# A change to a kernel

A Trainium2 kernel in Tile for eight cores. Each change is traced through the code before it is run; then its result is given, and at the end why.

## The inputs

From the reference program:

~~~python
kernel_name = 'mk_decoder_postln_d1_seqx_r4_730def'
~~~

The reference program's inputs, by name, type and shape, before any split over the cores:

~~~text
x: bfloat16 [4, 512, 256]
ctx_768: bfloat16 [4, 1601, 192]
L0_attn_Wq: bfloat16 [256, 256]
L0_attn_Wk: bfloat16 [256, 256]
L0_attn_Wv: bfloat16 [256, 256]
L0_attn_Wo: bfloat16 [256, 256]
L0_attn_gamma: bfloat16 [16]
L0_attn_beta: bfloat16 [16]
L0_xattn_Wq: bfloat16 [256, 512]
L0_xattn_Wk: bfloat16 [192, 512]
L0_xattn_Wv: bfloat16 [192, 512]
L0_xattn_Wo: bfloat16 [512, 256]
L0_xattn_bo: bfloat16 [256]
L0_ffn_gate_w: bfloat16 [8, 256]
L0_ffn_w1: bfloat16 [8, 512, 256]
L0_ffn_w2: bfloat16 [8, 256, 512]
L0_ffn_w3: bfloat16 [8, 512, 256]
~~~

## The kernel

This version passes the check below. Parts that the changes do not touch are left out, as marked.

~~~python
import concourse.bass as bass
import concourse.tile as tile
from concourse import mybir
from concourse.kernels.custom_comms.mesh import tile_mesh_allgather_device
BF = mybir.dt.bfloat16
F16 = mybir.dt.float16
F32 = mybir.dt.float32
AF = mybir.ActivationFunctionType
ALU = mybir.AluOpType
AX = mybir.AxisListType
L = 1601
NKT = 13
LAT = {"PE": {"PE": 0.0, "ACT": 0.26, "DVE": 0.22, "POOL": 0.2},
       "ACT": {"PE": 0.2, "ACT": 0.12, "DVE": 0.15, "POOL": 0.15},
       "DVE": {"PE": 0.12, "ACT": 0.15, "DVE": 0.13, "POOL": 0.16},
       "POOL": {"PE": 0.12, "ACT": 0.15, "DVE": 0.13, "POOL": 0.12}}
class Buf:
    def __init__(self, pool):
        self.pool, self.users, self.tile, self.idx = pool, [], None, None
    def __getitem__(self, k):
        return self.tile[k]
class Op:
    pass
class Sched:
    def __init__(self, pools):
        self.pools, self.ops = pools, []
        self.wr, self.rd = {}, {}
    def buf(self, pool):
        return Buf(pool)
    cur = 0.0
    def op(self, eng, fn, r=(), w=(), bufs=(), ready=0.0, bias=0.0):
        o = Op()
        o.w = list(w)
        o.eng, o.fn, o.ready, o.bias = eng, fn, ready, bias + self.cur
        o.deps, o.bufs, o.i = set(), list(bufs), len(self.ops)
        for n in r:
            o.deps.update(self.wr.get(n, ()))
        for n in w:
            o.deps.update(self.rd.get(n, ()))
            o.deps.update(self.wr.get(n, ()))
        for n in r:
            self.rd.setdefault(n, set()).add(o.i)
        for n in w:
            if n.startswith("+"):
                self.wr.setdefault(n, set()).add(o.i)
            else:
                self.wr[n], self.rd[n] = {o.i}, set()
        for b in bufs:
            b.users.append(o.i)
        o.deps.discard(o.i)
        self.ops.append(o)
        return o
    def run(self, slack=0.2):
# ... lines 54 to 59 left out
        for o in reversed(ops):
            rank[o.i] = min(d for _, d in o.eng) + max([rank[s] + 0.18 for s in succ[o.i]], default=0.0)
        free = {"ALL": 0.0, "PE": 0.0, "ACT": 0.0, "DVE": 0.0, "POOL": 0.0}
        end, on, done = {}, {}, set()
        queue = {}
# ... lines 65 to 67 left out
        while todo:
            cand = []
            for i in todo:
                o = ops[i]
                if not o.deps <= done:
                    continue
                t0, ok = o.ready, True
                for b in o.bufs:
                    if b.idx is None:
# ... lines 77 to 89 left out
                for e, d in o.eng:
                    if e == "ALL":
                        t = max([t0, free["PE"], free["ACT"], free["DVE"], free["POOL"]] + [end[x] + 0.25 for x in o.deps])
                    else:
                        t = max([t0, free[e]] + [end[x] + LAT[on[x]][e] for x in o.deps])
                    if best is None or t + d < best[0] + best[2]:
                        best = (t, e, d)
                cand.append((best[0], best[1], best[2], i))
            if not cand:
# ... lines 99 to 101 left out
                print({p: [(b.idx, [ops[u].w for u in b.users if u not in done]) for b in q[-3:]] for p, q in queue.items()})
            tm, e, _, _ = min(cand, key=lambda c: (c[0], -(rank[c[3]] + ops[c[3]].bias)))
            t, e, d, i = max((c for c in cand if c[1] == e and c[0] <= tm + slack),
                             key=lambda c: (rank[c[3]] + ops[c[3]].bias, -c[3]))
# ... lines 106 to 108 left out
            o.start, o.e = t, e
            end[i], on[i] = t + d, ("PE" if e == "ALL" else e)
            for f in (("PE", "ACT", "DVE", "POOL") if e == "ALL" else (e,)):
                free[f] = t + d
            for b in o.bufs:
                if b.idx is None:
                    p = phys.get(b.pool, b.pool)
                    b.idx = len(queue.setdefault(p, []))
                    queue[p].append(b)
            todo.discard(i)
            done.add(i)
            order.append(o)
        for o in order:
            for b in o.bufs:
                if b.tile is None:
                    b.tile = self.pools[b.pool][1]()
            o.fn(o.e)
        return max(end.values())
BIAS = (0, 0, 0, 10, 15, -5, 15, 15, 0, 5, 0)
SLACK = 0.02
DEN_LO = 1e-25
DEN_HI = 1e30
def input_shard_spec():
    return {
        "x": (("core_a", "core_b"), None, None),
        "ctx_768": (("core_a", "core_b"), None, None),
    }
def kernel(tc, ins, outs):
    nc = tc.nc
    out = outs[0]
    x = ins["x"][0]
    ctx = ins["ctx_768"][0]
    with (
        tc.sbuf_pool(name="const", bufs=1) as cp,
        tc.sbuf_pool(name="work", bufs=2) as wp,
        tc.psum_pool(name="pav", bufs=2) as pav,
        tc.psum_pool(name="psl", bufs=2) as psl,
        tc.psum_pool(name="pmm", bufs=2) as pmm,
    ):
        pools = {
            "S": (2, lambda: psl.tile([128, 2, 512], F32, name="s")),
            "M": (2, lambda: pmm.tile([128, 512], F32, name="m")),
            "H": (2, lambda: pmm.tile([128, 1024], F16, name="m")),
            "AV": (2, lambda: pav.tile([128, 512], F32, name="av")),
            "p2": (6, lambda: wp.tile([128, 2, 512], BF, name="p2", bufs=6)),
            "th": (3, lambda: wp.tile([128, 512], F32, name="th", bufs=3)),
            "u": (3, lambda: wp.tile([128, 512], F32, name="u", bufs=3)),
            "g": (3, lambda: wp.tile([128, 4, 128], BF, name="g", bufs=3)),
            "gh": (4, lambda: wp.tile([128, 4, 128], BF, name="gh", bufs=4)),
            "r": (3, lambda: wp.tile([128, 256], F32, name="r", bufs=3)),
# ... lines 159 to 161 left out
        ident = cp.tile([128, 128], F16, name="ident")
# ... lines 163 to 165 left out
        cen = cp.tile([128, 8, 16], F16, name="cen")
# ... lines 167 to 172 left out
        wqkv = cp.tile([128, 3, 2, 256], BF, name="wqkv")
        xT = cp.tile([128, 2, 512], BF, name="xT")
        gb = cp.tile([2, 4, 32], BF, name="gb")
# ... lines 176 to 178 left out
        nc.sync.dma_start(out=wqkv[:, 1], in_=wsrc[1])
        nc.sync.dma_start(out=xT[:], in_=x, transpose=True)
        ctxa = cp.tile([128, 1, 1616], BF, name="ctxa")
        ctxb = cp.tile([128, 1, 1616], BF, name="ctxb")
        nc.vector.memset(ctxa[:, :, 1600:1616], 0.0)
        nc.vector.memset(ctxb[:, :, 1600:1616], 0.0)
        nc.sync.dma_start(out=ctxa[:, :, 0:1600], in_=ctx[0:1600, 0:128], transpose=True)
        nc.sync.dma_start(out=ctxb[:, :, 0:1600], in_=ctx[0:1600, 64:192], transpose=True)
        nc.sync.dma_start(out=wqkv[:, 2], in_=wsrc[2])
        woT = cp.tile([128, 2, 256], BF, name="woT")
        nc.sync.dma_start(out=woT[:], in_=ins["L0_attn_Wo"][:], transpose=True)
        w1T = cp.tile([128, 8, 2, 512], BF, name="w1T")
        w3T = cp.tile([128, 8, 2, 512], BF, name="w3T")
        w2T = cp.tile([128, 8, 4, 256], BF, name="w2T")
        for e in range(8):
            nc.sync.dma_start(out=w1T[:, e], in_=ins["L0_ffn_w1"][e], transpose=True)
            nc.sync.dma_start(out=w3T[:, e], in_=ins["L0_ffn_w3"][e], transpose=True)
            nc.sync.dma_start(out=w2T[:, e], in_=ins["L0_ffn_w2"][e], transpose=True)
        wk2 = cp.tile([128, 2, 512], BF, name="wk2")
        wv2 = cp.tile([128, 2, 512], BF, name="wv2")
# ... lines 199 to 216 left out
        xo = cp.tile([128, 2, 256], BF, name="xo")
# ... lines 218 to 220 left out
        wq2 = cp.tile([128, 2, 512], BF, name="wq2")
        nc.gpsimd.dma_start(out=wq2[:], in_=ins["L0_xattn_Wq"].rearrange("(c p) n -> p c n", p=128))
        wo2 = cp.tile([128, 4, 256], BF, name="wo2")
        nc.gpsimd.dma_start(out=wo2[:], in_=ins["L0_xattn_Wo"].rearrange("(c p) n -> p c n", p=128))
        bo = cp.tile([128, 256], BF, name="bo")
        nc.gpsimd.dma_start(out=bo[:], in_=ins["L0_xattn_bo"][:].partition_broadcast(128))
        gwn = cp.tile([8, 256], BF, name="gwn")
        nc.gpsimd.dma_start(out=gwn[:], in_=ins["L0_ffn_gate_w"][:])
        masks = cp.tile([128, 2, 64], F16, name="masks")
# ... lines 230 to 233 left out
        mask = cp.tile([128, 64], F16, name="mask")
        nc.vector.tensor_copy(out=mask[:], in_=masks[:, bass.ds(h_dve, 1)].rearrange("p o f -> p (o f)"))
        eps5 = cp.tile([128, 1], F32, name="eps5")
        nc.vector.memset(eps5[:], 1e-5)
        mhalf = cp.tile([128, 1], F32, name="mhalf")
        nc.vector.memset(mhalf[:], -0.5)
        ones32 = cp.tile([128, 128], F32, name="ones32")
        nc.vector.memset(ones32[:], 1.0 / 256)
        knp = cp.tile([128, 4, 16, 32], F16, name="knp")
        qnp = cp.tile([128, 2, 16, 32], F16, name="qnp")
        nc.vector.memset(knp[:, :, :, 16:32], 0.0)
        nc.vector.memset(qnp[:, :, :, 16:32], 0.0)
        v1 = cp.tile([128, 4, 16, 17], F16, name="v1")
        nc.vector.memset(v1[:, :, :, 16:17], 1.0)
        v2 = cp.tile([128, NKT, 8, 65], BF, name="v2")
        nc.gpsimd.memset(v2[:, :, :, 64:65], 1.0)
        zer = cp.tile([128, 512], BF, name="zer")
        nc.vector.memset(zer[:], 0.0)
        pA = [cp.tile([128, 2, 2, 256], F16, name=f"pA{i}") for i in range(4)]
        for t in pA:
            nc.gpsimd.memset(t[:, :, :, 0:64], 0.0)
        def acc_mm(o, lhsT, rhs):
            nc.tensor.matmul(o, lhsT=lhsT, rhs=rhs, start=False, stop=True, skip_group_check=True)
        PE = lambda d: [("PE", d)]
        ACT = lambda d: [("ACT", d)]
        DVE = lambda d: [("DVE", d)]
        POOL = lambda d: [("POOL", d)]
        def copy(e, out, in_):
            if e == "ACT":
                nc.scalar.copy(out=out, in_=in_)
            elif e == "DVE":
                nc.vector.tensor_copy(out=out, in_=in_)
            else:
                nc.gpsimd.tensor_copy(out=out, in_=in_)
        def eng(e):
            return nc.vector if e == "DVE" else nc.gpsimd
        def evac(n, out, in_, r=(), w=(), bufs=(), bias=0.0):
            op([("ACT", n * 0.000833 + 0.06), ("DVE", n * 0.00104 + 0.06)], lambda e: copy(e, out(), in_()), r, w, bufs, bias=bias)
        def transposes(pt, src, n, r, w, b, off=0):
            def f(e):
                for c in range(n):
                    nc.tensor.transpose(pt[:, off + 128 * c:off + 128 * c + 128], src[:, 128 * c:128 * c + 128], ident[:])
            op(PE(0.066 * n), f, r, w, [b])
        wkT = cp.tile([128, 2, 256], F16, name="wkT")
        wvT = cp.tile([128, 2, 256], F16, name="wvT")
        wqT = cp.tile([128, 2, 256], F16, name="wqT")
        nc.scalar.preload_act_table_set("natural_log_exp_and_others")
        cenf = cen[:].rearrange("p a b -> p (a b)")
        def wprep(i, rhs, dst, nm, ready):
            b = Buf("M")
            def f(e):
                for dc in range(2):
                    for oc in range(2):
                        nc.tensor.matmul(b[:, 256 * dc + 128 * oc:256 * dc + 128 * oc + 128],
                                         lhsT=wqkv[:, i, oc, 128 * dc:128 * dc + 128],
                                         rhs=rhs, start=(oc + dc == 0), stop=True, skip_group_check=True)
            op(PE(0.27), f, [], ["p" + nm], [b], ready=ready)
            evac(512, lambda: dst[:], lambda: b[:].rearrange("p (a b) -> p a b", a=2), ["p" + nm], [nm], [b])
# ... lines 292 to 294 left out
        gbT = cp.tile([128, 2], F32, name="gbT")
        epc = cp.tile([128, 1], F32, name="epc")
        g0 = cp.tile([128, 2], F32, name="g0")
        g2 = cp.tile([128, 2], F32, name="g2")
        csq = cp.tile([128, 1], F32, name="csq")
        bg = Buf("M")
        op(PE(0.05), lambda e: nc.tensor.matmul(bg[:, 0:2], lhsT=gb[:].rearrange("p a b -> p (a b)"), rhs=ident[0:2, 0:2],
                                                start=True, stop=True), [], ["pg"], [bg], ready=6.5)
        op(DVE(0.07), lambda e: nc.vector.tensor_copy(out=g0[:], in_=bg[:, 0:2]), ["pg"], ["g0"], [bg])
        op(DVE(0.07), lambda e: nc.vector.tensor_tensor(out=g2[:], in0=g0[:], in1=g0[:], op=ALU.mult), ["g0"], ["g2"])
        op(DVE(0.07), lambda e: nc.vector.scalar_tensor_tensor(out=g2[:, 0:1], in0=g2[:, 0:1], scalar=16.0, in1=g2[:, 1:2],
                                                               op0=ALU.mult, op1=ALU.add), ["g2"], ["g2"])
        op(PE(0.3), lambda e: nc.tensor.matmul(bg[:, 4:5], lhsT=ones32[:], rhs=g2[:, 0:1], start=True, stop=True,
                                               skip_group_check=True), ["g2"], ["pg2"], [bg])
        op(DVE(0.07), lambda e: nc.vector.tensor_scalar(out=csq[:], in0=bg[:, 4:5], scalar1=1e-20, scalar2=None, op0=ALU.max),
           ["pg2"], ["csq"], [bg])
# ... lines 311 to 316 left out
        kT = cp.tile([128, 4, 512], F16, name="kT")
        qT = cp.tile([128, 4, 256], F16, name="qT")
        def feat(tag, b, ps3, dst, dstT):
            sq = Buf("th")
            ssq = cp.tile([128, 32], F32, name="ssq" + tag)
            rs = cp.tile([128, 32], F32, name="rs" + tag)
# ... lines 323 to 327 left out
            def lnexp(e):
                nc.scalar.activation(out=rs[:], in_=ssq[:], func=AF.Ln, scale=1.0 / 16, bias=eps5[:])
                nc.scalar.activation(out=rs[:], in_=rs[:], func=AF.Exp, scale=-0.5)
# ... lines 331 to 338 left out
            for i in range(2):
                def tr(e, i=i):
                    for g in range(4):
                        nc.tensor.transpose(ptv()[:, g, i], dst[:, i, 4 * g:4 * g + 4].rearrange("p a f -> p (a f)"), ident[:])
                op(PE(0.27), tr, [f"n{tag}{i}"], [f"t{tag}{i}"], [h])
            def ev(e):
                i_ = ptv().rearrange("p g n t -> p g (n t)")
                if e == "DVE":
                    nc.vector.tensor_scalar(out=dstT, in0=i_, scalar1=gbT[:, 0:1], scalar2=gbT[:, 1:2], op0=ALU.mult, op1=ALU.add)
                else:
                    nc.scalar.activation(out=dstT, in_=i_, func=AF.Identity, scale=gbT[:, 0:1], bias=gbT[:, 1:2])
            op([("DVE", 0.72), ("ACT", 1.1)], ev, [f"t{tag}0", f"t{tag}1", "gbT"], ["T" + tag], [h])
        def qproj():
            b = Buf("M")
            def f(e):
                for blk in range(2):
                    for dc in range(2):
                        nc.tensor.matmul(b[:, 256 * blk:256 * blk + 256],
                                         lhsT=xT[:, dc, bass.ds(h_pe + 256 * blk, 128, step=2)],
                                         rhs=wqT[:, dc], start=(dc == 0 and blk == 0), stop=(dc == 1), skip_group_check=True)
            op(PE(0.53), f, ["wqT"], ["projq"], [b], ready=5.5)
            feat("q", b, lambda: b[:].rearrange("p (b d) -> p b d", b=2), qnp[:], qT[:])
        def kproj1(tp):
            b = Buf("M")
            def f(e):
                for tt in range(2):
                    for dc in range(2):
                        t0 = (2 * tp + tt) * 128
                        nc.tensor.matmul(b[:, 256 * tt:256 * tt + 256], lhsT=xT[:, dc, t0:t0 + 128], rhs=wkT[:, dc],
                                         start=(dc == 0 and tt == 0), stop=(dc == 1), skip_group_check=True)
            op(PE(0.53), f, ["wkT"], [f"projk{tp}"], [b], ready=5.5)
            feat(f"k{tp}", b, lambda: b[:].rearrange("p (b d) -> p b d", b=2), knp[:, 2 * tp:2 * tp + 2],
                 kT[:, :, 256 * tp:256 * tp + 256])
        def vproj1(tp):
            b = Buf("M")
            def f(e):
                for tt in range(2):
                    for dc in range(2):
                        t0 = (2 * tp + tt) * 128
                        nc.tensor.matmul(b[:, 256 * tt:256 * tt + 256], lhsT=xT[:, dc, t0:t0 + 128], rhs=wvT[:, dc],
                                         start=(dc == 0 and tt == 0), stop=(dc == 1), skip_group_check=True)
            op(PE(0.53), f, ["wvT"], [f"pv{tp}"], [b], ready=5.5)
            evac(512, lambda: v1[:, 2 * tp:2 * tp + 2, :, 0:16], lambda: b[:].rearrange("p (n h f) -> p n h f", n=2, f=16),
                 [f"pv{tp}"], [f"v1{tp}"], [b])
        kT2 = cp.tile([128, 4, 1604], BF, name="kT2")
        def kvproj2():
            for kt in range(NKT):
                r = min(128, L - 128 * kt)
                b = Buf("AV")
                def f(e, b=b, kt=kt, r=r):
                    for i, c in enumerate((ctxa, ctxb)):
                        nc.tensor.matmul(b[0:r], lhsT=c[:, 0, 128 * kt:128 * kt + r], rhs=wv2[:, i],
                                         start=(i == 0), stop=(i == 1))
                op(PE(0.53), f, [], [f"pv2{kt}"], [b], ready=9.3)
                evac(512, lambda kt=kt, r=r: v2[0:r, kt, :, 0:64],
                     lambda b=b, r=r: b[0:r].rearrange("p (h f) -> p h f", f=64), [f"pv2{kt}"], [f"v2{kt}"], [b])
            for tq in range(4):
                for hp in range(4):
                    b = Buf("AV")
                    t0 = 401 * tq
                    def f(e, b=b, hp=hp, t0=t0):
                        for i, c in enumerate((ctxa, ctxb)):
                            nc.tensor.matmul(b[:, 0:401], lhsT=wk2[:, i, 128 * hp:128 * hp + 128],
                                             rhs=c[:, 0, t0:t0 + 401], start=(i == 0), stop=(i == 1))
                    op(PE(0.42), f, [], [f"pk2{tq}{hp}"], [b], ready=9.3)
                    evac(401, lambda hp=hp, t0=t0: kT2[:, hp, t0:t0 + 401], lambda b=b: b[:, 0:401],
                         [f"pk2{tq}{hp}"], [f"kT2{tq}{hp}"], [b])
        x1 = cp.tile([128, 2, 256], F32, name="x1")
        x1h = cp.tile([128, 2, 256], F16, name="x1h")
        x1b = cp.tile([128, 2, 256], F32, name="x1b")
        x2 = cp.tile([128, 2, 256], F32, name="x2")
        x2h = cp.tile([128, 2, 2, 256], F16, name="x2h")
        pows, sends = {}, []
        def layernorm(tag, rt, src, outs_):
            st = cp.tile([128, 6], F32, name="st" + tag)
            mv = cp.tile([128, 2], F32, name="mv" + tag)
            rs = cp.tile([128, 1], F32, name="lr" + tag)
# ... lines 416 to 419 left out
            def fpow(e):
                pows[tag] = p_ = nc.gpsimd.tensor_tensor(out=rs[:], in0=rs[:], in1=mhalf[:], op=ALU.pow)
                if tag == "x20":
                    tc.hold_ready_signals([list(range(8))], p_.ins)
# ... lines 424 to 427 left out
        def l1_block(blk):
            py = Buf("M")
            pyf = lambda: py[:, 0:272].rearrange("p (h f) -> p h f", f=17)
            first = [True]
            nu = 0
            avn = []
            for g in range(0, 4, 2 if blk == 0 else 1):
                for a in (0, 2):
                    sb = Buf("S")
                    gs = (g, g + 1) if blk == 0 else (g,)
                    w = 256 if blk == 0 else 512
                    p = pA[nu % 4]
                    pn = f"p1{nu % 4}"
                    tag = f"{blk}{nu}"
                    pf = p[:].rearrange("p e g c -> p e (g c)")
                    pv = pf.rearrange("p e (g c) -> p (e g) c", c=w)
                    def fs(e, sb=sb, gs=gs, w=w, a=a):
                        for gi, gg in enumerate(gs):
                            tiles = [(2 * blk + 1, 64, 64, 64), (2 * blk, 128, 0, 128)]
                            if blk == 1:
                                tiles += [(0, 256, 0, 128), (1, 384, 0, 128)]
                            for j, c0, q0, n in tiles:
                                for e2 in range(2):
                                    r0 = 32 * (a + e2)
                                    nc.tensor.matmul(sb[:, e2, w * gi + c0:w * gi + c0 + n],
                                                     lhsT=kT[r0:r0 + 16, gg, 128 * j:128 * j + 128],
                                                     rhs=qT[r0:r0 + 16, gg, 128 * blk + q0:128 * blk + q0 + n],
                                                     start=(gi == 0 and c0 == 64), stop=True, skip_group_check=True)
                    op(PE(0.5 if blk == 0 else 0.58), fs, ["Tq", "Tk0"] + ["Tk1"] * blk, ["sc" + tag], [sb])
                    def fq(e, sb=sb, pv=pv, w=w):
                        scv = sb[:].rearrange("p e (g c) -> p (e g) c", c=w)[:, :, 64:w]
                        if e == "ACT":
                            nc.scalar.activation(out=pv[:, :, 64:w], in_=scv, func=AF.Square)
                        else:
                            t = wp.tile([128, 1024], F16, name="t1", bufs=1)
                            tv = t[:].rearrange("p (m c) -> p m c", c=w)[:, :, 64:w]
                            nc.vector.tensor_copy(out=tv, in_=scv)
                            nc.vector.tensor_tensor(out=pv[:, :, 64:w], in0=tv, in1=tv, op=ALU.mult)
                    op([("ACT", 0.69 if blk == 0 else 0.8), ("DVE", 1.4 if blk == 0 else 1.65)], fq, ["sc" + tag], [pn], [sb])
                    def fm(e, pv=pv, w=w):
                        m = 1024 // w
                        pm = pv[:, :, 64:192].rearrange("p m (s c) -> p m s c", c=64)
                        mb = mask[:].unsqueeze(1).unsqueeze(1).to_broadcast([128, m, 2, 64])
                        eng(e).tensor_tensor(out=pm, in0=pm, in1=mb, op=ALU.mult)
                    op([("DVE", 0.335 if blk == 0 else 0.2), ("POOL", 1.1 if blk == 0 else 0.57)], fm, [pn], [pn])
                    def fa(e, gs=gs, pf=pf, w=w, a=a):
                        for gi, gg in enumerate(gs):
                            for e2 in range(2):
                                hd = 4 * gg + a + e2
                                for ji, j in enumerate((2 * blk + 1, 2 * blk, 0, 1)[0:2 if blk == 0 else 4]):
                                    nc.tensor.matmul(pyf()[:, hd], lhsT=pf[:, e2, w * gi + 128 * ji:w * gi + 128 * ji + 128],
                                                     rhs=v1[:, j, hd], start=first[0], stop=True, skip_group_check=True)
                                    first[0] = False
                    op(PE(0.3 if blk == 0 else 0.35), fa, [pn, "v10"] + ["v11"] * blk, ["av" + tag], [py])
                    avn.append("av" + tag)
                    nu += 1
            b = str(blk)
            dn = cp.tile([128, 16], F32, name="dn" + b)
            y = cp.tile([128, 256], F16, name="y" + b)
# ... lines 487 to 493 left out
            yT = cp.tile([128, 256], F16, name="yT" + b)
# ... lines 495 to 497 left out
            def fo(e):
                for c in range(2):
                    nc.tensor.matmul(po[:, 0:256], lhsT=yT[:, 128 * c:128 * c + 128], rhs=woT[:, c], start=(c == 0), stop=(c == 1))
            op(PE(0.264), fo, ["yT" + b], ["po" + b], [po])
            r = Buf("r")
# ... lines 503 to 508 left out
        qT2 = cp.tile([128, 2, 512], F16, name="qT2")
        den2 = cp.tile([128, 2, 2, 4], F32, name="den2")
        av = [Buf("AV"), Buf("AV")]
        def av_init():
            for i in range(2):
                op(PE(0.27), lambda e, i=i: nc.tensor.matmul(av[i][:], lhsT=zer[:, 0:128], rhs=zer[:], start=True, stop=True,
                                                             skip_group_check=True),
                   [f"v2{kt}" for kt in range(NKT)] + [f"kT2{t}{hp}" for t in range(4) for hp in range(4)], ["avx%d" % i], [av[i]])
        def l2_q(blk):
            b = str(blk)
            h = Buf("H")
            x1T = cp.tile([128, 256], F16, name="x1T" + b)
            transposes(h, x1h[:, blk], 2, ["x1h" + b], ["x1Tp" + b], h)
            evac(256, lambda: x1T[:], lambda: h[:, 0:256], ["x1Tp" + b], ["x1T" + b], [h])
            pq = Buf("M")
            def f(e):
                for hp in range(4):
                    for dc in range(2):
                        nc.tensor.matmul(pq[:, 128 * hp:128 * hp + 128], lhsT=wq2[:, dc, 128 * hp:128 * hp + 128],
                                         rhs=x1T[:, 128 * dc:128 * dc + 128], start=(hp == 0 and dc == 0), stop=True,
                                         skip_group_check=True)
            op(PE(0.53), f, ["x1T" + b], ["pq" + b], [pq])
            evac(512, lambda: qT2[:, blk], lambda: pq[:], ["pq" + b], ["qT2" + b], [pq])
        def l2_attn(blk, bias):
            for kt in range(NKT):
                r = min(128, L - 128 * kt)
                sb, p = Buf("S"), Buf("p2")
                tag = f"{blk}{kt}"
                kn = sorted({min(3, (128 * kt) // 401), min(3, (128 * kt + r - 1) // 401)})
                def fs(e, sb=sb, kt=kt, r=r):
                    for hp in range(4):
                        for e2 in range(2):
                            nc.tensor.matmul(sb[0:r, e2, 128 * hp:128 * hp + 128],
                                             lhsT=kT2[64 * e2:64 * e2 + 64, hp, 128 * kt:128 * kt + r],
                                             rhs=qT2[64 * e2:64 * e2 + 64, blk, 128 * hp:128 * hp + 128],
                                             start=(hp == 0), stop=True, skip_group_check=True)
                op(PE(0.45), fs, ([f"s2{blk}{kt - 1}"] if kt else []) + [f"qT2{blk}"] + [f"kT2{t}{hp}" for t in kn for hp in range(4)], ["s2" + tag], [sb], bias=bias)
                op(ACT(0.905), lambda e, sb=sb, p=p, r=r: nc.scalar.activation(out=p[0:r], in_=sb[0:r], func=AF.Exp, scale=0.125),
                   ["s2" + tag], ["p2" + tag, "+exps"], [sb, p], bias=bias)
                def fa(e, p=p, kt=kt, r=r):
                    for hp in range(4):
                        for e2 in range(2):
                            hd = 2 * hp + e2
                            acc_mm(av[hd // 4][:, 65 * (hd % 4):65 * (hd % 4) + 65], p[0:r, e2, 128 * hp:128 * hp + 128],
                                   v2[0:r, kt, hd])
                op(PE(0.35), fa, ["p2" + tag, f"v2{kt}", "avx0", "avx1"], [f"o2{tag}"], [p] + av, bias=bias)
        fbP = cp.tile([128, NKT * 128], BF, name="fbP")
        fbT = cp.tile([128, NKT * 128], BF, name="fbT")
        fbq = cp.tile([128, 2, 128], F16, name="fbq")
        identb = cp.tile([128, 128], BF, name="identb")
        nc.vector.tensor_copy(out=identb[:], in_=ident[:])
        def fallback(blk, y):
            mx = wp.tile([128, 4], F32, name="fmx", bufs=1)
            nm = wp.tile([128, 1], F32, name="fnm", bufs=1)
            rc = wp.tile([128, 1], F32, name="frc", bufs=1)
            nc.vector.memset(fbP[:, L:NKT * 128], 0.0)
            nc.vector.memset(fbq[:], 0.0)
            with tc.For_i(0, 4, hint_engines=()) as hp:
                for e2 in range(2):
                    rows = slice(64 * e2, 64 * e2 + 64)
                    nc.vector.tensor_copy(out=fbq[rows, e2], in_=qT2[rows, blk, bass.ds(128 * hp, 128)])
                    for ps in range(2):
                        for c in range(4):
                            n = min(401, L - 401 * c)
                            t = pmm.tile([128, 512], F32, name="m")
                            nc.tensor.matmul(t[:, 0:n], lhsT=fbq[:, e2],
                                             rhs=kT2[:, bass.ds(hp, 1), 401 * c:401 * c + n].rearrange("p o t -> p (o t)"),
                                             start=True, stop=True)
                            if ps == 0:
                                nc.vector.tensor_reduce(out=mx[:, c:c + 1], in_=t[:, 0:n], axis=AX.X, op=ALU.max)
                            else:
                                nc.scalar.activation(out=fbP[:, 401 * c:401 * c + n], in_=t[:, 0:n], func=AF.Exp,
                                                     scale=0.125, bias=nm[:])
                        if ps == 0:
                            nc.vector.tensor_reduce(out=nm[:], in_=mx[:], axis=AX.X, op=ALU.max)
                            nc.vector.tensor_scalar(out=nm[:], in0=nm[:], scalar1=-0.125, scalar2=None, op0=ALU.mult)
                    for k0 in range(0, NKT, 7):
                        k1 = min(NKT, k0 + 7)
                        t = pmm.tile([128, 1024], BF, name="m")
                        for kt in range(k0, k1):
                            nc.tensor.transpose(t[:, 128 * (kt - k0):128 * (kt - k0) + 128], fbP[:, 128 * kt:128 * kt + 128],
                                                identb[:])
                        nc.vector.tensor_copy(out=fbT[:, 128 * k0:128 * k1], in_=t[:, 0:128 * (k1 - k0)])
                    t = pmm.tile([128, 512], F32, name="m")
                    for kt in range(NKT):
                        r = min(128, L - 128 * kt)
                        nc.tensor.matmul(t[:, 0:65], lhsT=fbT[0:r, 128 * kt:128 * kt + 128],
                                         rhs=v2[0:r, kt, bass.ds(2 * hp + e2, 1)].rearrange("p o f -> p (o f)"),
                                         start=(kt == 0), stop=(kt == NKT - 1))
                    nc.vector.reciprocal(out=rc[:], in_=t[:, 64:65])
                    nc.vector.tensor_scalar(out=y[:, bass.ds(128 * hp + 64 * e2, 64)], in0=t[:, 0:64], scalar1=rc[:], scalar2=None,
                                            op0=ALU.mult)
        def guard(blk, y):
            b = str(blk)
            ok = cp.tile([128, 8], F32, name="ok" + b)
            cnt = cp.tile([128, 1], F32, name="cnt" + b)
            flag = cp.tile([1, 1], mybir.dt.int32, name="flag" + b)
            d = den2[:, blk].rearrange("p a h -> p (a h)")
            dn = [f"den{b}0", f"den{b}1"]
            op(DVE(0.07), lambda e: nc.vector.tensor_scalar(out=ok[:], in0=d, scalar1=DEN_LO, scalar2=None, op0=ALU.is_ge),
               dn, ["ok" + b])
            op(DVE(0.14), lambda e: nc.vector.scalar_tensor_tensor(out=ok[:], in0=d, scalar=DEN_HI, in1=ok[:], op0=ALU.is_le,
                                                                   op1=ALU.mult, accum_out=cnt[:]), dn + ["ok" + b], ["ok" + b])
            pf = Buf("M")
            op(PE(0.1), lambda e: nc.tensor.matmul(pf[0:1, 0:1], lhsT=cnt[:], rhs=ones32[:, 0:1], start=True, stop=True),
               ["ok" + b], ["pf" + b], [pf])
            op(DVE(0.07), lambda e: nc.vector.tensor_scalar(out=flag[:], in0=pf[0:1, 0:1], scalar1=3.999, scalar2=None,
                                                            op0=ALU.is_lt), ["pf" + b], ["flag" + b], [pf])
            def branch(e):
                rv = nc.values_load(flag[0:1, 0:1])
                with tc.If(rv != 0):
                    fallback(blk, y)
            op([("ALL", 0.7)], branch, ["flag" + b], [f"y2{b}0", f"y2{b}1"], [])
        def l2_out(blk):
            b = str(blk)
            pof = lambda i: av[i][:, 0:260].rearrange("p (h f) -> p h f", f=65)
            on = [f"o2{blk}{kt}" for kt in range(NKT)]
            for i in range(2):
                op(DVE(0.07), lambda e, i=i: nc.vector.tensor_copy(out=den2[:, blk, i], in_=pof(i)[:, :, 64]),
                   on, [f"den{blk}{i}"], av)
            dn = cp.tile([128, 2, 4], F32, name="dn2" + b)
            op(DVE(0.12), lambda e: nc.vector.reciprocal(out=dn[:], in_=den2[:, blk]), [f"den{blk}0", f"den{blk}1"], ["dn2" + b])
            y = cp.tile([128, 512], F16, name="y2" + b)
            for i in range(2):
                op(DVE(0.335), lambda e, i=i: nc.vector.tensor_tensor(
                    out=y[:, 256 * i:256 * i + 256].rearrange("p (h f) -> p h f", f=64), in0=pof(i)[:, :, 0:64],
                    in1=dn[:, i].unsqueeze(2).to_broadcast([128, 4, 64]), op=ALU.mult),
                   ["dn2" + b], [f"y2{b}{i}"], av)
                op(DVE(0.28), lambda e, i=i: nc.vector.memset(av[i][:, 0:260], 0.0), [f"y2{b}{i}"] + on, ["avx%d" % i], av,
                   bias=-3 if blk == 0 else -10)
            guard(blk, y)
            h = Buf("H")
            yT = cp.tile([128, 512], F16, name="y2T" + b)
            for i in range(2):
                transposes(h, y[:, 256 * i:256 * i + 256], 2, [f"y2{b}{i}"], [f"y2Tp{b}{i}"], h, off=256 * i)
            evac(512, lambda: yT[:], lambda: h[:, 0:512], [f"y2Tp{b}0", f"y2Tp{b}1"], ["y2T" + b], [h])
            po = Buf("M")
            def fo(e):
                for c in range(4):
                    nc.tensor.matmul(po[:, 0:256], lhsT=yT[:, 128 * c:128 * c + 128], rhs=wo2[:, c], start=(c == 0), stop=(c == 3))
            op(PE(0.53), fo, ["y2T" + b], ["po2" + b], [po])
            r = Buf("r")
            op(DVE(0.335), lambda e: nc.vector.tensor_tensor(out=r[:], in0=po[:, 0:256], in1=x1b[:, blk], op=ALU.add),
               ["po2" + b, "x1b" + b], ["r2" + b], [po, r])
            layernorm("x2" + b, r, "r2" + b, [(x2h[:, blk, 0], "x2h" + b, DVE(0.32)),
                                              (x2[:, blk], "x2" + b, [("DVE", 0.32), ("POOL", 0.7)])])
        x2T = cp.tile([128, 2, 2, 256], F16, name="x2T")
        gwT = cp.tile([128, 2, 8], F16, name="gwT")
        gbc = cp.tile([128, 2, 8, 128], F16, name="gbc")
        gw16 = cp.tile([8, 256], F16, name="gw16")
        def gate_setup():
            op(POOL(0.34), lambda e: nc.gpsimd.tensor_copy(out=gw16[:], in_=gwn[:]), [], ["gw16"], ready=14.0, bias=-40)
            h = Buf("H")
            def f(e):
                for c in range(2):
                    nc.tensor.transpose(h[:, 8 * c:8 * c + 8], gw16[:, 128 * c:128 * c + 128], ident[0:8, 0:8])
            op(PE(0.05), f, ["gw16"], ["gwTp"], [h], bias=-40)
            op(DVE(0.07), lambda e: nc.vector.tensor_copy(out=gwT[:], in_=h[:, 0:16].rearrange("p (c e) -> p c e", e=8)),
               ["gwTp"], ["gwT"], [h], bias=-40)
        def gate_block(blk):
            b = str(blk)
            op(DVE(0.335), lambda e: nc.vector.tensor_tensor(out=x2h[:, blk, 1], in0=x2[:, blk], in1=x2h[:, blk, 0],
                                                             op=ALU.subtract), ["x2" + b, "x2h" + b], ["x2l" + b])
            for i, nm in ((0, "x2h"), (1, "x2l")):
                h = Buf("H")
                transposes(h, x2h[:, blk, i], 2, [nm + b], [nm + "Tp" + b], h)
                evac(256, lambda i=i: x2T[:, blk, i], lambda h=h: h[:, 0:256], [nm + "Tp" + b], [nm + "T" + b], [h])
            ps = Buf("M")
            def f(e):
                for n in range(4):
                    i, c = n // 2, n % 2
                    nc.tensor.matmul(ps[:, 0:8], lhsT=x2T[:, blk, i, 128 * c:128 * c + 128], rhs=gwT[:, c],
                                     start=(n == 0), stop=(n == 3))
            op(PE(0.12), f, ["x2hT" + b, "x2lT" + b, "gwT"], ["gsp" + b], [ps])
            s = cp.tile([128, 8], F32, name="gs" + b)
            m8 = cp.tile([128, 8], F32, name="m8" + b)
            ex = cp.tile([128, 8], F32, name="gex" + b)
            nm = cp.tile([128, 1], F32, name="gnm" + b)
            sm = cp.tile([128, 1], F32, name="gsm" + b)
            gt = cp.tile([128, 8], F16, name="gt" + b)
            op(DVE(0.07), lambda e: nc.vector.tensor_copy(out=s[:], in_=ps[:, 0:8]), ["gsp" + b], ["gs" + b], [ps])
            op(DVE(0.08), lambda e: nc.vector.max(out=m8[:], in_=s[:]), ["gs" + b], ["m8" + b])
            op(DVE(0.07), lambda e: nc.vector.tensor_scalar(out=nm[:], in0=m8[:, 0:1], scalar1=-1.0, scalar2=None, op0=ALU.mult),
               ["m8" + b], ["nm" + b])
            op(ACT(0.19), lambda e: nc.scalar.activation(out=ex[:], in_=s[:], func=AF.Exp, bias=nm[:]),
               ["gs" + b, "nm" + b], ["gex" + b, "+exps"])
            op(DVE(0.14), lambda e: nc.vector.scalar_tensor_tensor(out=ex[:], in0=s[:], scalar=m8[:, 1:2], in1=ex[:], op0=ALU.is_ge,
                                                                   op1=ALU.mult, accum_out=sm[:]),
               ["gs" + b, "m8" + b, "gex" + b], ["gex" + b])
            op(DVE(0.08), lambda e: nc.vector.reciprocal(out=sm[:], in_=sm[:]), ["gex" + b], ["gsm" + b])
            op(DVE(0.13), lambda e: nc.vector.tensor_scalar(out=gt[:], in0=ex[:], scalar1=sm[:], scalar2=1.0 if blk else 0.5,
                                                            op0=ALU.mult, op1=ALU.mult), ["gsm" + b, "gex" + b], ["gt" + b])
            h = Buf("H")
            def fb(e):
                for e2 in range(8):
                    nc.tensor.transpose(h[:, 128 * e2:128 * e2 + 128], gt[:, e2:e2 + 1].to_broadcast([128, 128]), ident[:])
            op(PE(0.53), fb, ["gt" + b], ["gbp" + b], [h])
            evac(1024, lambda: gbc[:, blk].rearrange("p e t -> p (e t)"), lambda: h[:], ["gbp" + b], ["gbc" + b], [h])
        def moe(blk, bias):
            c0 = 260 if blk == 0 else 0
            b_ = str(blk)
            dn_ = []
            for e_ in range(8):
                tag = f"{blk}{e_}"
                wrdy = 12.5 + 3.6 * e_
                gseq = [f"g{blk}{e_ - 1}"] if e_ else (["g07"] if blk else [])
                if e_ == 3:
                    gseq = gseq + ["gbc" + b_]
                seq = [f"h3{blk}{e_ - 1}"] if e_ else (["h307"] if blk else [])
                if (blk == 0 and e_ < 2) or (blk == 1 and e_ % 3 == 2):
                    B1, B3 = Buf("M"), Buf("M")
                    bb = [B1, B3]
                    p1, p3 = (lambda B1=B1: B1[:]), (lambda B3=B3: B3[:])
                    b1, b3 = [B1], [B3]
                else:
                    B1 = Buf("S")
                    p1, p3 = (lambda B1=B1: B1[:, 0]), (lambda B1=B1: B1[:, 1])
                    b1, b3 = [B1], [B1]
                def up(e, w, p, e_=e_):
                    for ft in range(4):
                        for dc in range(2):
                            nc.tensor.matmul(p()[:, 128 * ft:128 * ft + 128], lhsT=w[:, e_, dc, 128 * ft:128 * ft + 128],
                                             rhs=x2T[:, blk, 0, 128 * dc:128 * dc + 128], start=(ft == 0 and dc == 0), stop=True,
                                             skip_group_check=True)
                op(PE(0.53), lambda e, p=p1, up=up: up(e, w1T, p), ["x2hT" + b_] + seq + (["gbc" + b_] if e_ >= 2 else []), ["h1" + tag], b1, ready=wrdy, bias=bias)
                op(PE(0.53), lambda e, p=p3, up=up: up(e, w3T, p), ["x2hT" + b_, "h1" + tag], ["h3" + tag], b3, ready=wrdy, bias=bias)
                g, gh = Buf("g"), Buf("gh")
                if blk == 0:
# ... lines 737 to 739 left out
                    op(DVE(0.6), lambda e, t=t, u=u, p=p1: nc.vector.scalar_tensor_tensor(
                        out=u[:], in0=t[:], scalar=1.0, in1=p(), op0=ALU.add, op1=ALU.mult),
                       ["h1" + tag, "th" + tag], ["u" + tag], b1 + [t, u], bias=bias)
                else:
                    u = Buf("u")
                    op(ACT(0.48), lambda e, u=u, p=p1: nc.scalar.activation(out=u[:], in_=p(), func=AF.Silu),
                       ["h1" + tag, "tbl2"], ["u" + tag], b1 + [u], bias=bias)
                op(DVE(0.6), lambda e, g=g, u=u, p=p3: nc.vector.tensor_tensor(
                    out=g[:].rearrange("p f t -> p (f t)"), in0=u[:], in1=p(), op=ALU.mult),
                   ["h3" + tag, "u" + tag] + gseq, ["g" + tag], b3 + [u, g], bias=bias)
                op([("DVE", 0.335), ("POOL", 1.1)], lambda e, g=g, gh=gh, e_=e_: eng(e).tensor_tensor(
                    out=gh[:], in0=g[:], in1=gbc[:, blk, e_].unsqueeze(1).to_broadcast([128, 4, 128]), op=ALU.mult),
                   ["g" + tag, "gbc" + b_], ["gh" + tag], [g, gh], bias=bias)
                def down(e, gh=gh, e_=e_):
                    for ft in range(4):
                        for i in range(2):
                            acc_mm(av[i][:, c0:c0 + 128], gh[:, ft], w2T[:, e_, ft, 128 * i:128 * i + 128])
                op(PE(0.53), down, ["gh" + tag] + (["avx0", "avx1"] if blk else []), ["mo" + tag], [gh] + av, ready=wrdy, bias=bias)
                dn_.append("mo" + tag)
            r = Buf("r")
# ... lines 760 to 764 left out
            mine = cp.tile([128, 256], BF, name="mine" + b_)
            every = cp.tile([128, 8, 256], BF, name="every" + b_)
            layernorm("x3" + b_, r, "r3" + b_, [(mine[:], "mine" + b_, DVE(0.32))])
            def send(e):
                tile_mesh_allgather_device(tc, every[:], mine[:], "R p f -> S p R f", replica_groups=[list(range(8))])
                dst = out[:, 256 * blk:256 * blk + 256].rearrange("b (p two) d -> p b (two d)", two=2)
                src = every[:].rearrange("p (b two) d -> p b (two d)", two=2)
                nc.sync.dma_start(out=dst[:, 0:2], in_=src[:, 0:2])
                nc.scalar.dma_start(out=dst[:, 2:4], in_=src[:, 2:4])
            if blk == 0:
                op(POOL(4.0), send, ["mine" + b_], ["send" + b_])
            else:
                sends.append(send)
        def group(bias, *fs):
            sch.cur = bias
            for f in fs:
                f()
            sch.cur = 0.0
        bs = BIAS
        group(bs[0], qproj, lambda: kproj1(0), lambda: vproj1(0))
        group(bs[10], lambda: kproj1(1), lambda: vproj1(1))
        op(ACT(1.28), lambda e: nc.scalar.preload_act_table_set("exp_and_others"), ["+lnexp"], ["tbl"], bias=30)
        group(bs[1], lambda: l1_block(0), lambda: l2_q(0))
        group(bs[2], lambda: l1_block(1), lambda: l2_q(1))
        group(bs[3], kvproj2, av_init, gate_setup)
        group(bs[4], lambda: l2_attn(0, 0))
        group(bs[5], lambda: l2_out(0), lambda: gate_block(0))
        group(bs[6], lambda: l2_attn(1, 0))
        group(bs[7], lambda: l2_out(1), lambda: gate_block(1))
        op(ACT(1.28), lambda e: nc.scalar.preload_act_table_set("silu_and_others"), ["+exps"], ["tbl2"])
        group(bs[8], lambda: moe(0, 0))
        group(bs[9], lambda: moe(1, 0))
        E_ = mybir.EngineType
        with tc.manual_schedule(engines={E_.PE, E_.Activation, E_.DVE, E_.Pool}):
            print("model", sch.run(SLACK))
        sends[0]("POOL")
~~~

## The check

Each version is built for the chip and then run in the instruction-level simulator with its race detector on. The run must end, and the outputs must be finite and agree with the reference within bounds. A version can fail by a data race, a semaphore race, a deadlock, NaN or inf, wrong values, a read of memory that it has not written, or a refusal by the build. The simulator fills memory that was never written with NaN and refuses most reads of bytes that still belong to an earlier tile. Tile gives a tile its slot at its first write; tiles of one tag take their slots in the order in which the code first writes them, while other ready work may be reordered; a deadlock over slots is found when the kernel is built. The race detector takes semaphore waits and drains, with what follows from them, as order. Queue order serves between TensorE's matmuls and transposes, except in the row-tile case below; on another engine it does not order a compute instruction's write after an earlier compute instruction's read, whatever the distance. It also counts as data races, when nothing orders them, two engines on one PSUM bank and 32-partition quadrant, reads included; two matmuls from different row tiles of one tiling mode into one bank and quadrant; and two Pool instructions in which different Q7 cores both read or both write the same 16 partitions, the cores being counted from each operand's start partition. A wait on an engine's compute instruction covers its earlier compute instructions. Most reads of SBUF or PSUM bytes last written under another tensor's name are refused, padding included.

## Change 1, to the kernel above

~~~diff
--- before.py
+++ after.py
@@ -124,8 +124,8 @@
                     b.tile = self.pools[b.pool][1]()
             o.fn(o.e)
         return max(end.values())
-BIAS = (0, 0, 0, 10, 15, -5, 15, 15, 0, 5, 0)
-SLACK = 0.02
+BIAS = (0, 5, 5, 20, 20, -5, 10, 10, -5, 10, 0, 30, 10, 30, 60, -30, 10)
+SLACK = 0.1
 DEN_LO = 1e-25
 DEN_HI = 1e30
 def input_shard_spec():
@@ -381,7 +381,7 @@
             evac(512, lambda: v1[:, 2 * tp:2 * tp + 2, :, 0:16], lambda: b[:].rearrange("p (n h f) -> p n h f", n=2, f=16),
                  [f"pv{tp}"], [f"v1{tp}"], [b])
         kT2 = cp.tile([128, 4, 1604], BF, name="kT2")
-        def kvproj2():
+        def vproj2():
             for kt in range(NKT):
                 r = min(128, L - 128 * kt)
                 b = Buf("AV")
@@ -392,6 +392,7 @@
                 op(PE(0.53), f, [], [f"pv2{kt}"], [b], ready=9.3)
                 evac(512, lambda kt=kt, r=r: v2[0:r, kt, :, 0:64],
                      lambda b=b, r=r: b[0:r].rearrange("p (h f) -> p h f", f=64), [f"pv2{kt}"], [f"v2{kt}"], [b])
+        def kproj2():
             for tq in range(4):
                 for hp in range(4):
                     b = Buf("AV")
@@ -704,12 +705,12 @@
                     nc.tensor.transpose(h[:, 128 * e2:128 * e2 + 128], gt[:, e2:e2 + 1].to_broadcast([128, 128]), ident[:])
             op(PE(0.53), fb, ["gt" + b], ["gbp" + b], [h])
             evac(1024, lambda: gbc[:, blk].rearrange("p e t -> p (e t)"), lambda: h[:], ["gbp" + b], ["gbc" + b], [h])
-        def moe(blk, bias):
+        def moe(blk, biases):
             c0 = 260 if blk == 0 else 0
             b_ = str(blk)
             dn_ = []
             for e_ in range(8):
-                tag = f"{blk}{e_}"
+                tag, bias = f"{blk}{e_}", biases[e_]
                 wrdy = 12.5 + 3.6 * e_
                 gseq = [f"g{blk}{e_ - 1}"] if e_ else (["g07"] if blk else [])
                 if e_ == 3:
@@ -785,15 +786,19 @@
         group(bs[10], lambda: kproj1(1), lambda: vproj1(1))
         op(ACT(1.28), lambda e: nc.scalar.preload_act_table_set("exp_and_others"), ["+lnexp"], ["tbl"], bias=30)
         group(bs[1], lambda: l1_block(0), lambda: l2_q(0))
-        group(bs[2], lambda: l1_block(1), lambda: l2_q(1))
-        group(bs[3], kvproj2, av_init, gate_setup)
+        group(bs[2], lambda: l1_block(1))
+        group(bs[11], lambda: l2_q(1))
+        group(bs[3], vproj2)
+        group(bs[12], kproj2, av_init, gate_setup)
         group(bs[4], lambda: l2_attn(0, 0))
-        group(bs[5], lambda: l2_out(0), lambda: gate_block(0))
+        group(bs[5], lambda: l2_out(0))
+        group(bs[13], lambda: gate_block(0))
         group(bs[6], lambda: l2_attn(1, 0))
-        group(bs[7], lambda: l2_out(1), lambda: gate_block(1))
+        group(bs[7], lambda: l2_out(1))
+        group(bs[14], lambda: gate_block(1))
         op(ACT(1.28), lambda e: nc.scalar.preload_act_table_set("silu_and_others"), ["+exps"], ["tbl2"])
-        group(bs[8], lambda: moe(0, 0))
-        group(bs[9], lambda: moe(1, 0))
+        moe(0, [bs[8] if e < 4 else bs[15] for e in range(8)])
+        moe(1, [bs[9] if e < 4 else bs[16] for e in range(8)])
         E_ = mybir.EngineType
         with tc.manual_schedule(engines={E_.PE, E_.Activation, E_.DVE, E_.Pool}):
             print("model", sch.run(SLACK))
~~~

### Trace

1. The diff, hunk by hunk.
   - `BIAS` grows to 17 entries with new values, and `SLACK` goes from 0.02 to 0.1. These feed priorities in `Sched.run`, and so the issue order of all "S", "M"/"H", "AV", p2, u, g and gh buffers.
   - `kvproj2` is split into `vproj2` and `kproj2`. They use "AV" banks, `v2` and `kT2`.
   - `moe(blk, biases)` takes a list, one bias per expert.
   - Group calls are split: `l2_q(1)`, `vproj2`, `kproj2, av_init, gate_setup`, `gate_block(0)` and `gate_block(1)` get their own biases. `moe` is called outside `group`.

2. Python names and indices. `(0, 5, 5, 20, 20, -5, 10, 10, -5, 10, 0, 30, 10, 30, 60, -30, 10)` has 17 entries. The highest index used is `bs[16]` = 10, `bs[15]` = -30 and `bs[14]` = 60. The comprehension gives 8 biases, and `biases[e_]` reads 0 to 7. `bias` is now a local of `moe`, set in the loop before any printed use; the left-out lines that use it inside or after the loop find it set. `sch.cur` is 0.0 outside `group`, so `moe` runs with `cur` 0. `vproj2` and `kproj2` do not clash with `vproj1` and `kproj1`; `kproj2` reads `ctxa`, `ctxb`, `wk2`, `kT2`, all outer names. No shape changes and no SBUF is added.

3. Is the construction order of ops, which decides `deps`, altered? Before: l1_block(0), l2_q(0), l1_block(1), l2_q(1), the V loop, the K loop, av_init, gate_setup, l2_attn(0), l2_out(0), gate_block(0), l2_attn(1), l2_out(1), gate_block(1), tbl2, moe 0, moe 1. After: the same sequence. `deps` is therefore identical. What can change is which legal topological order is emitted, since `if not o.deps <= done: continue` still holds for every candidate. The question becomes whether any order allowed by the names is wrong.

4. The accumulators `av`. `av_init` reads all 13 `v2{kt}` and 16 `kT2` names, so with bias 20 on V and 10 on K it still follows every evacuation. It writes `avx0` and `avx1`; `l2_attn` reads them. In `l2_out(0)` the memset of `av[i][:, 0:260]` lists `on` and `y2` and writes `avx`, so block 1's `fa` follows it. `moe(1)` reads `avx` as last written by block 1's memset. `moe(0)` names no `avx`, yet it writes columns 260:388 and reaches `gh` only through `x2hT0`, `y20` and `o20{kt}`, hence after `av_init`. Its columns lie outside 0:260. The bits were set by the 512-column zero matmul with `start=True`, and all later writers use `start=False`. The Trainium skill's PSUM page says VectorE writes leave those bits alone, so adding to the memset zeros is right in any of these orders.

5. The `pA` tiles. Block 0 needs zeros at columns 256:320 of each e-half (w = 256), while block 1 (w = 512) overwrites 64:512. If block 1 ran first on `pA[0]`, block 0 would read nonzero rows. Both blocks have bias 5 now. The name `p1{nu % 4}` closes it: block 1's `fq` writes `p10`, so it depends on `rd["p10"]`, which holds block 0's `fa`. Unit nu = 0, nu = 3 and block 1's nu = 7 (`p13`) follow the same chain.

6. Activation tables. `tbl2` reads `+exps`, which every attention Exp and both gate Exps have joined by construction. The fallback's Exp is not in that set, but gate_block(1)'s Exp descends from `y21*`, which `branch` writes; so silu loads later. The "tbl" load reads `+lnexp` and has bias 30 as before.

7. Slot cycles in "AV". Two slots; each projection buffer is freed by its evacuation, and `av` takes both only after all 29 are done. No wait can close on itself.

8. Slot cycles in "M"/"H", two slots together. Experts 0 and 1 of `moe(0)` take both. Their release needs `u` and `g`; `g00` needs no `gbc0`, and `g01` needs only `g00`; three g slots hold both. So the slots come back even if `gbc0`, which needs an "H", is not ready; experts from 2 on wait for `gbc`. In block 1, experts 2 and 5 take "M", both after `gbc1`. Two experts cannot each hold one half, since `h1` of the next waits for `h3` of the last. `py` of l1_block(1) is first written after `Tk1`, `v11`; two `py` held together both finish without another "M". The slot test itself (lines 77 to 89) is left out.

9. The branch. `op([("ALL", 0.7)], branch, ..., [])` names no buffer, yet `fallback` takes `pmm` tiles of tag "m". If an "m" tile written before the branch has its last reader emitted after it, would the fallback's first matmul wait for a release behind the branch? For branch 0 the live candidates are `pq` of `l2_q(1)` and the `gate_setup` "H". `l2_q(1)` rises from 15 to 30, so it tends to be finished earlier; `gate_setup` stays at 10 - 40 = -30. For branch 1 they are the gate_block(0) buffers, now 30 instead of -5, and experts 0 and 1 of `moe(0)`, at -5 instead of 0. The 13 Exp steps of l2_attn(1) cost about 12 µs, which leaves time for those two experts to release their slots before branch 1. Whether `run` keeps "ALL" back until "m" is drained stands in left-out lines; the printed lines do not decide it. This stays an open risk of a build-time deadlock.

10. Races. PSUM banks: l1 scores put each `e2` in its own bank, with row tiles 32·(a+e2); the next unit in that slot comes after its reader released it. `l2_attn` has 64-row tiles in separate banks and the chain `s2{blk}{kt-1}`. Apart from pairs of TensorE instructions, which get queue order only, Tile generates the semaphores for whatever order is emitted, so reordering does not remove one that these accesses need. Pool work reaches full 128-partition operands starting at partition 0, apart from `gw16` on 8 partitions, so each core keeps its own partitions.

11. The collective. `send` for block 0 follows `mine0`, which descends from x20's `fpow`, where `hold_ready_signals` is placed. `sends[0]` comes after `run`. All cores build the same order.

12. Weighing. Dependencies are unchanged, and every name-permitted order examined gives the right data. The riskiest access is the fallback's "m" tile in `branch`; the two expert slots releasing without `gbc` (`gseq` for e_ of 0 and 1) and the earlier gate_block(0) speak against a cycle, though left-out lines keep it from being certain. The forecast is a pass, with a slot deadlock as the likeliest failure.

Verdict before the run: it passes the check (chance of passing: 80 in 100).

### Result

The version deadlocked.

~~~text
concourse.bass_interp.DeadlockException: Deadlock detected!
Tile m_1080 (needed by I-1066, BassTileConditionalBlock from kernel.py::620) is waiting for a slot of tag 'm' (without tag= or offset=, a tile's tag is its name) of pool 'pmm' (bufs=2); only 1 of that tag's slots is held (by m_938), but this control-flow block can't start until as many are free as its body uses.
If the tiles on a line above must be live at the same time, raise bufs= for their tag or give some of them another tag.
Core 0, ins I-1199, InstTensorScalarPtr from kernel.py::488 deadlocked waiting for instruction I-1066, BassTileConditionalBlock from kernel.py::620 to start in instruction I-1199
Core 0, ins I-1200, InstReciprocal from kernel.py::490 deadlocked waiting for instruction I-1199, InstTensorScalarPtr from kernel.py::488 to complete in instruction I-1200
Core 0, ins I-1201, InstTensorTensor from kernel.py::491 deadlocked waiting for instruction I-1200, InstReciprocal from kernel.py::490 to complete in instruction I-1201
Core 0, ins I-1201, InstTensorTensor from kernel.py::491 deadlocked waiting for instruction I-1199, InstTensorScalarPtr from kernel.py::488 to start in instruction I-1201
Core 0, ins I-1203, InstMatmult from kernel.py::275 deadlocked waiting for instruction I-1201, InstTensorTensor from kernel.py::491 to complete in instruction I-1203
Core 0, ins I-1203, InstMatmult from kernel.py::275 deadlocked waiting for instruction I-1066, BassTileConditionalBlock from kernel.py::620 to start in instruction I-1203
Core 0, ins I-1203, InstMatmult from kernel.py::275 deadlocked waiting for instruction I-1184, InstMatmult from kernel.py::596 to start in instruction I-1203
Core 0, ins I-1204, InstMatmult from kernel.py::275 deadlocked waiting for instruction I-1201, InstTensorTensor from kernel.py::491 to complete in instruction I-1204
[cut]
~~~

## Trying a fix

Block I-1066, the `tc.If` of `branch`, uses both "m" slots (m_1080 is the fallback's), but m_938 holds one. I-1199 at line 488, in `l1_block`'s left-out tail, waits on DVE behind the block. Block 0's tail precedes either branch by name, so m_938 is likely block 1's `py`, opened before `branch` and last read after it. The message is cut there. Step 9 raised this risk but did not name `py`. The new `BIAS` and `SLACK` likely set this order off; no name orders block 1's tail before branch 0. One repair is to close every opened M or H buffer before an "ALL" op. The candidate test in `run` also covers experts 0 and 1 before branch 1; `branch` cannot name them, being built earlier.

~~~diff
--- before.py
+++ after.py
@@ -71,4 +71,7 @@
                 o = ops[i]
                 if not o.deps <= done:
+                    continue
+                if o.eng[0][0] == "ALL" and any(b.pool in ("M", "H") and not done.issuperset(b.users)
+                                                for q in queue.values() for b in q):
                     continue
                 t0, ok = o.ready, True
~~~

A branch becomes a candidate only when all users of every opened M or H buffer are emitted, so both "m" slots can be released before the block. The new risk is a held branch that an open buffer itself needs. In the printed code `py`, `pq`, the gate buffers and experts 0 and 1 descend from no branch they could precede, so they drain. Biases and slack stay as changed. Left-out users and a different later order remain the doubt. Chance of passing: 84 in 100.

The patched version passed the check.

The run confirms that holding an "ALL" op while an opened M or H buffer has unissued users removes the deadlock; it was not run on a chip. It does not show that `m_938` was `py`, which rests on left-out lines, nor which bias or slack value set the order off. The patch cures the fault: a branch whose body needs both slots waits in any case. It gives up issuing a branch while such a buffer is open, and keeps the whole change. The guard for the experts before branch 1 was not tested alone.

## Why change 1 failed

A conditional block is one unit in each engine's order and, as the message puts it for tag "m" here, can't start until as many of the slots are free as its body uses. The message states this rule. This body uses both "m" slots, so every "m" buffer written ahead of the block must have its last reader ahead of it too. The bare `pmm.tile(..., name="m")` calls of `fallback` are invisible to `run`, since the op lists no buffer. Before the change, nothing printed except the order that the old biases and `SLACK` happened to give protected these lines.

On a chip. The build stops while the instructions are being ordered, so no program exists and nothing reaches a chip.

The trace in hindsight. Step 9 asked the deciding question and then listed too few holders: "For branch 0 the live candidates are `pq` of `l2_q(1)` and the `gate_setup` "H"". It omitted `py` of `l1_block(1)`, the buffer that step 8 had just discussed.

Its comfort that `l2_q(1)` "rises from 15 to 30, so it tends to be finished earlier" does not hold. `l2_q(1)` needs `x1h1` from `l1_block(1)`, and `rank` passes durations, not `bias`, to predecessors, so a higher bias on the successor pulls none of them forward. The figure is wrong as well: `l2_q(1)` shared `bs[2]`, which was 0, so it rose from 0 to 30.

Step 9 was right that left-out lines could hold a guard; the run shows that they hold no sufficient one. The printed ones show an empty `bufs` for the branch, and its "ALL" time uses only `t0`, the engines' `free` and the dependencies' `end`. Following the names would have shown that no dependency orders `l1_block(1)` against `branch` of block 0. Step 12's "Dependencies are unchanged" settled the data, not the slots. What it found to "speak against a cycle", the experts' slots and the earlier `gate_block(0)`, bears only on branch 1, since both descend from branch 0.

To carry over. When priorities in a list scheduler change, check each conditional block that allocates tiles without declaring them: ask whether dependencies or a slot test force the last readers of enough earlier buffers of that tag ahead of the block to free the slots its body uses (here all of them), and remember that a bias on a successor need not lift its predecessors.
